# A change to a kernel

A Trainium2 kernel in raw Bass. Each change is traced through the code before it is run; then its result is given, and at the end why.

## The inputs

From the reference program:

~~~python
kernel_name = 'mk_vit_tower_cls_d1_tok_img1024_r4_cda388'
~~~

The reference program's inputs, by name, type and shape:

~~~text
x: float32 [32, 3, 96, 96]
cls_tok: float32 [1, 1, 256]
L0_tok_W: float32 [256, 768]
L0_tok_b: float32 [256]
L0_attn_Wq: float32 [256, 256]
L0_attn_Wk: float32 [256, 256]
L0_attn_Wv: float32 [256, 256]
L0_attn_Wo: float32 [256, 256]
L0_attn_bo: float32 [256]
L0_attn_betas: float32 [1, 4, 1, 1]
L0_attn_mem: float32 [4, 64, 64]
L0_attn_z: float32 [4, 64, 1]
L0_ffn_shared_w1: float32 [1024, 256]
L0_ffn_shared_w2: float32 [256, 1024]
L0_ffn_experts_w1: float32 [8, 1024, 256]
L0_ffn_experts_w2: float32 [8, 256, 1024]
L0_ffn_gate_w: float32 [8, 256]
~~~

## The kernel

This version passes the check below. Parts that the changes do not touch are left out, as marked.

~~~python
from contextlib import ExitStack
import concourse.bass as bass
from concourse import mybir
ALU = mybir.AluOpType
ACT = mybir.ActivationFunctionType
F32 = mybir.dt.float32
F16 = mybir.dt.float16
U32 = mybir.dt.uint32
I32 = mybir.dt.int32
AX_X = mybir.AxisListType.X
P = 128
IMAGES, SEQ, D = 32, 37, 256
PER_TILE = 3
T = PER_TILE * SEQ
NT = -(-IMAGES // PER_TILE)
TOKENS = IMAGES * SEQ
LAST = TOKENS - (NT - 1) * T
HEADS, HD = 4, 64
KC = D // P
PATCH = 768
PC = PATCH // P
EXPERTS, HIDDEN = 8, 1024
HC = HIDDEN // P
SLOT_TILES = (2 * TOKENS + EXPERTS * (P - 1)) // P
EPS = 1e-5
ROUND = 1.5 * 2.0 ** 23
X_SCALE, W_SCALE, H_SCALE, G_SCALE = 64.0, 64.0, 16.0, 2.0 ** 14
CHUNK = 1024
CHUNKS = 4
EW = CHUNKS * 2 * CHUNK
STAGES = 6
EARLY = 4
RING = 5
def build(nc, patches, w_embed, embed_bias, w_qk, w_v, w_o, out_bias, betas, mem, z, w_ffn, w_gate,
          ident, ident16, causal, before, valid, token_id, dummy_id, lower, iota, steps, out):
    x_rows = nc.dram_tensor("x_rows", [NT * T, 2 * D], F16, kind="Internal").ap()
    with ExitStack() as ctx:
        def sb(name, shape, dt=F32):
            return ctx.enter_context(nc.sbuf_tensor(name, shape, dt))
        def sem(name):
            return ctx.enter_context(nc.semaphore(name))
        bank = [ctx.enter_context(nc.psum_tensor(f"bank{i}", [P, 512], F32)) for i in range(8)]
# ... lines 43 to 63 left out
        def part(*dims):
            n = 1
            for d in dims:
                n *= d
            ap = space[:, used[0]:used[0] + n]
            used[0] += n
            assert used[0] <= (EXPERTS + 1 - EARLY) * EW // 2
            if len(dims) == 2:
                return ap.rearrange("p (a b) -> p a b", b=dims[1])
            if len(dims) == 3:
                return ap.rearrange("p (a b c) -> p a b c", b=dims[1], c=dims[2])
            return ap
# ... lines 76 to 222 left out
        def staged(eng, c):
            eng.wait_ge(stage_in[c % STAGES], 16 * (c // STAGES + 1))
        NCHUNK = (EXPERTS + 1) * CHUNKS
        FRONT_CHUNKS = EARLY * CHUNKS
        STEPS = NT + 5
        def chunks_at(step):
            first, last = 1, STEPS - 1
            if not first <= step < last:
                return range(0)
            return range(FRONT_CHUNKS * (step - first) // (last - first),
                         FRONT_CHUNKS * (step + 1 - first) // (last - first))
        LATE_SHARED = [0] + [1] * 10
        LATE_SLOT = [2, 2, 2, 1, 1, 1, 1]
        LATE_COUNTS = LATE_SHARED + LATE_SLOT
        assert FRONT_CHUNKS + sum(LATE_COUNTS) == NCHUNK
        def late_at(n):
            if n >= len(LATE_COUNTS):
                return range(0)
            first = FRONT_CHUNKS + sum(LATE_COUNTS[:n])
            return range(first, first + LATE_COUNTS[n])
        def wait_split(eng, chunks):
            eng.wait_ge(w_lo, chunks)
        def pair_of(c, w):
            both = weights[:, bass.ds(2 * CHUNK * c, 2 * CHUNK)]
            return both.rearrange("p (g w d) -> p g w d", w=2, d=D)[:, :, w]
        def hi_of(c):
            return pair_of(c, 0)
        def lo_of(c):
            return pair_of(c, 1)
        def staged_of(c):
            return stage[:, c % STAGES].rearrange("p (g d) -> p g d", d=D)
        def w_rows(c):
            return w_ffn[c // CHUNKS, :, CHUNK * (c % CHUNKS):CHUNK * (c % CHUNKS + 1)]
# ... lines 256 to 259 left out
            def load_chunk(c):
                last = c - STAGES
                if last >= 0:
                    wait_split(sp, last + 1)
                sp.dma_start(stage[:, c % STAGES], w_rows(c)).then_inc(stage_in[c % STAGES], 16)
            def load_patches(t):
                if t >= 2:
                    sp.wait_ge(embed_ready, t - 1)
                sp.dma_start(s_patch[:, t % 2].rearrange("p a b -> p (a b)"),
                             patches[t]).then_inc(patches_in[t % 2], 16)
# ... lines 270 to 305 left out
        def _(pe):
# ... lines 307 to 323 left out
            def turn_prob(t):
                pe.wait_ge(prob_ready, t + 1)
                if t >= 1:
                    pe.wait_ge(prob_t_ready, t)
                for hd in range(HEADS):
                    mm = nc.tensor.transpose(bank[2][0:T, hd * T:(hd + 1) * T],
                                             prob[0:T, t % 2, hd * T:(hd + 1) * T], s_id[0:T, 0:T])
                mm.then_inc(prob_turned, 1)
            def turn_attn(t):
                pe.wait_ge(attn_ready, t + 1)
                if t >= 1:
                    pe.wait_ge(attn_t_ready, t)
                if t >= 2:
                    pe.wait_ge(x2_t_ready, t - 1)
                for k in range(KC):
                    mm = nc.tensor.transpose(bank[3][:, k * T:(k + 1) * T],
                                             attn[0:T, t % 2, k * P:(k + 1) * P], s_id[0:T, 0:T])
                mm.then_inc(attn_turned, 1)
            def turn_xln(t):
                pe.wait_ge(xln_ready, t + 1)
                if t == 0:
                    pe.wait_ge(consts_in, 5 * 16)
                if t >= 1:
                    pe.wait_ge(xln_t_ready, t)
                if t >= 3:
                    pe.wait_ge(dens_ready, t - 2)
                for k in range(KC):
                    mm = nc.tensor.transpose(bank[1][:, k * T:(k + 1) * T],
                                             xln[0:T, t % 2, k * P:(k + 1) * P], s_id[0:T, 0:T])
                mm.then_inc(xln_turned, 1)
            def embed(t):
                if t == 0:
                    pe.wait_ge(embed_in, 16)
                pe.wait_ge(patches_in[t % 2], 16 * (t // 2 + 1))
                if t >= 5:
                    pe.wait_ge(h2_ready, t - 4)
                if t >= 1:
                    pe.wait_ge(h_ready, t)
                for k in range(PC):
                    mm = nc.tensor.matmul(bank[4][0:T, 0:D], s_patch[:, t % 2, k], s_we[:, k],
                                          start=(k == 0), stop=(k == PC - 1))
                mm.then_inc(embed_ready, 1)
            def turn_rows(t):
                pe.wait_ge(row_lo_ready, t + 1)
                pe.wait_ge(attn_t_ready, min(t + 2, NT))
                if t >= 1:
                    pe.wait_ge(x2_t_ready, t)
                for q in range(4):
                    mm = nc.tensor.transpose(bank[3][:].bitcast(F16)[:, q * 128:q * 128 + T],
                                             rows[0:T, t, q * P:(q + 1) * P], id16[0:T, 0:T])
                mm.then_inc(x2_turned, 1)
            def project(t):
                pe.wait_ge(xln_t_ready, t + 1)
                if t >= 1:
                    pe.wait_ge(qk_copied, t)
                for o in range(4):
                    for k in range(KC):
                        mm = nc.tensor.matmul(bank[5][:, o * T:(o + 1) * T], s_wqk[:, k, o],
                                              xln_t[:, t % 2, k], start=(k == 0), stop=(k == KC - 1))
                mm.then_inc(qk_ready, 1)
                if t >= 1:
                    pe.wait_ge(v_copied, t)
                if t >= 5:
                    pe.wait_ge(top_done, t - 4)
                for k in range(KC):
                    mm = nc.tensor.matmul(bank[6][0:T, 0:D], xln_t[:, t % 2, k], s_wv[:, k],
                                          start=(k == 0), stop=(k == KC - 1))
                mm.then_inc(v_ready, 1)
            def mix_values(t):
                pe.wait_ge(prob_t_ready, t + 1)
                pe.wait_ge(v_copied, t + 1)
                pe.wait_ge(sq_ready, t + 1)
                pe.wait_ge(prob_ready, min(t + 2, NT))
                for hd in range(HEADS):
                    nc.tensor.matmul(bank[7][0:T, hd * HD:(hd + 1) * HD],
                                     prob_t[0:T, t % 2, hd * T:(hd + 1) * T],
                                     v[0:T, t % 3, hd * HD:(hd + 1) * HD], start=True, stop=True)
                for k in range(KC):
                    nc.tensor.matmul(bank[7][0:T, D + k * P:D + (k + 1) * P], sq[:, t % 3, k],
                                     s_mem[:, k], start=True, stop=True)
                pe.wait_ge(xln_t_ready, min(t + 3, NT))
                for k in range(KC):
                    mm = nc.tensor.matmul(bank[1][0:T, 2 * k:2 * k + 2], sq[:, t % 3, k],
                                          s_z[:, k], start=True, stop=True)
                mm.then_inc(mixed_ready, 1)
            def project_out(t):
                pe.wait_ge(attn_t_ready, t + 1)
                pe.wait_ge(h_ready, min(t + 5, NT))
                if t >= 1:
                    pe.wait_ge(h2_ready, t)
                for k in range(KC):
                    mm = nc.tensor.matmul(bank[4][0:T, D:2 * D], attn_t[:, t % 2, k], s_wo[:, k],
                                          start=(k == 0), stop=(k == KC - 1))
                mm.then_inc(wo_ready, 1)
            def logits(t):
                pe.wait_ge(x2_t_ready, t + 1)
                if t == 0:
                    pe.wait_ge(gate_pair_ready, 1)
                pe.wait_ge(v_copied, min(t + 5, NT))
                if t >= 1:
                    pe.wait_ge(top_done, t)
                turned = x2_t[:, t % 2].bitcast(F16)
                prods = [(0, 0), (0, 1), (1, 0)]
                for k in range(KC):
                    for n, (a, b) in enumerate(prods):
                        q = 2 * a + k
                        mm = nc.tensor.matmul(bank[6][0:T, D:D + EXPERTS], turned[:, q * T:(q + 1) * T],
                                              gate_pair[:, k, b], start=(k == 0 and n == 0),
                                              stop=(k == KC - 1 and n == 2))
                mm.then_inc(logits_ready, 1)
            for s in range(STEPS):
                if 0 <= s - 3 < NT:
                    turn_prob(s - 3)
                if 0 <= s - 1 < NT:
                    turn_xln(s - 1)
                if s < NT:
                    embed(s)
                if 0 <= s - 4 < NT:
                    turn_attn(s - 4)
                if 0 <= s - 2 < NT:
                    scores(s - 2)
                if 0 <= s - 1 < NT:
                    project(s - 1)
                if 0 <= s - 4 < NT:
                    project_out(s - 4)
                if 0 <= s - 5 < NT:
                    turn_rows(s - 5)
                if 0 <= s - 3 < NT:
                    mix_values(s - 3)
                if 0 <= s - 5 < NT:
                    logits(s - 5)
            def ranks():
                pe.wait_ge(members_ready, 1)
                pe.wait_ge(route_in, 7 * 16)
                pe.wait_ge(ones_ready, 1)
                flat = bank[7][0:T, 0:(NT + 1) * 8]
                nc.tensor.matmul(flat, s_before[0:T, :], member[0:T].rearrange("p a b -> p (a b)"),
                                 start=True, stop=False)
                for t in range(NT):
                    later = flat[:, (t + 1) * 8:].rearrange("p (a b) -> p a b", b=8)
                    src = member[0:T, t:t + 1, :].broadcast_to([T, NT - t, 8])
                    mm = nc.tensor.matmul(later, ones[0:T, :], src, start=False, stop=(t == NT - 1))
                mm.then_inc(ranks_ready, 1)
            def inverse():
                pe.wait_ge(tables_ready, 1)
                pe.wait_ge(tile_values_ready, 1)
                for a in range(2 * NT):
                    mm = nc.tensor.matmul(bank[7][:, 0:5 * SLOT_TILES], in_row[0:T, a],
                                          in_tile[0:T, a].rearrange("p c b -> p (c b)"),
                                          start=(a == 0), stop=(a == 2 * NT - 1))
                mm.then_inc(inverse_ready, 1)
            def turn(n, b, src, m):
                for q in range(4):
                    mm = nc.tensor.transpose(bank[4][:].bitcast(F16)[:, q * P:q * P + m],
                                             src[0:m, q * P:(q + 1) * P], id16[0:m, 0:m])
                mm.then_inc(x_turned, 1)
            def up(n, b, m, base):
                pe.wait_ge(x_t_ready, n + 1)
                for half_ in range(2):
                    for c in range(4):
                        o = bank[2 * b + half_][:, c * P:c * P + m]
                        col = (4 * half_ + c) * P
                        for k in range(KC):
                            for w, x in ((0, 0), (0, 1), (1, 0)):
                                mm = nc.tensor.matmul(
                                    o, weights[:, bass.ds(base + 2 * k * CHUNK + 2 * (col - col % D)
                                                          + w * D + col % D, P)],
                                    x_t[:, b, (2 * x + k) * P:(2 * x + k) * P + m],
                                    start=(k == 0 and w + x == 0), stop=(k == 1 and w == 1))
                    mm.then_inc(hid_ready, 1)
            def down(n, b, m, base):
                for c in range(HC):
                    if c % 4 == 0:
                        pe.wait_ge(lo_ready, 2 * n + c // 4 + 1)
                    at = base + 2 * KC * CHUNK + c * 2 * D
                    nc.tensor.matmul(bank[5 + b][0:m, :], hid_hi[:, b, c * P:c * P + m],
                                     weights[:, bass.ds(at, 2 * D)], start=(c == 0), stop=False)
                    mm = nc.tensor.matmul(bank[5 + b][0:m, 0:D], hid_lo[:, b, c * P:c * P + m],
                                          weights[:, bass.ds(at, D)], start=False, stop=(c == HC - 1))
                mm.then_inc(y_ready, 1)
            pe.wait_ge(h2_ready, NT)
            turn(0, 0, rows[:, 0], T)
            pe.wait_ge(attn_ready, NT)
            pe.wait_ge(x2_t_ready, NT)
            wait_split(pe, CHUNKS)
            up(0, 0, T, 0)
            ranks()
            turn(1, 1, rows[:, 1], T)
            up(1, 1, T, 0)
            turn(2, 0, rows[:, 2], T)
            down(0, 0, T, 0)
            def shared_pair(n):
                for b in range(2):
                    up(n + b, b, T, 0)
                    turn(n + b + 1, 1 - b, rows[:, bass.ds(n + b + 1, 1)].rearrange("p a b -> p (a b)"), T)
                    down(n + b - 1, 1 - b, T, 0)
            with pe.Fori(1, 3) as i:
                shared_pair(2 * i)
            inverse()
            with pe.Fori(3, (NT - 1) // 2) as i:
                shared_pair(2 * i)
            up(NT - 1, 0, T, 0)
            def expert(j):
                return pe.value_load(expert_of[0:1, bass.ds(j, 1)], min_val=EW, max_val=EXPERTS * EW)
            def rows_of(j, r, quad):
                pe.wait_ge(slot_rows_in[r], 16 * (quad + 1))
                turn(NT + j, (NT + r) % 2, slot_rows[:, r], P)
            rows_of(0, 0, 0)
            down(NT - 2, 1, T, 0)
            pe.wait_ge(experts_known, 1)
            wait_split(pe, 2 * CHUNKS)
            up(NT, NT % 2, P, expert(0))
            rows_of(1, 1, 0)
            down(NT - 1, 0, T, 0)
            def slot_step(j, r, quad_next, last_expert):
                this_expert = expert(j)
                if j < EXPERTS:
                    wait_split(pe, (j + 2) * CHUNKS)
                up(NT + j, (NT + r) % 2, P, this_expert)
                if quad_next is not None:
                    rows_of(j + 1, (r + 1) % 4, quad_next)
                down(NT + j - 1, (NT + r + 1) % 2, P, last_expert)
                return this_expert
            last = expert(0)
            for j in range(1, SLOT_TILES):
                last = slot_step(j, j % 4, (j + 1) // 4 if j + 1 < SLOT_TILES else None, last)
            down(NT + SLOT_TILES - 1, (NT + SLOT_TILES - 1) % 2, P, last)
        @block.scalar
        def _(act):
            def exps(t):
                act.wait_ge(max_ready, t + 1)
                if t >= 2:
                    act.wait_ge(prob_turned, t - 1)
                for hd in range(HEADS):
                    src = bank[7 * (hd % 2)][0:T, (hd // 2) * T:(hd // 2 + 1) * T]
                    top_ = 2 * (hd % 2) + hd // 2
                    last = nc.scalar.activation(prob[0:T, t % 2, hd * T:(hd + 1) * T], src, ACT.Exp,
                                                bias=neg_max[0:T, t % 2, top_:top_ + 1],
                                                accum_out=mix[0:T, t % 4, HEADS + hd:HEADS + hd + 1])
                last.then_inc(prob_ready, 1)
            def copy_xln_t(t):
                act.wait_ge(xln_turned, t + 1)
                if t >= 2:
                    act.wait_ge(v_ready, t - 1)
                nc.scalar.copy(xln_t[:, t % 2].rearrange("p a b -> p (a b)"),
                               bank[1][:, 0:KC * T]).then_inc(xln_t_ready, 1)
            def copy_prob_t(t):
                act.wait_ge(prob_turned, t + 1)
                if t >= 2:
                    act.wait_ge(mixed_ready, t - 1)
                nc.scalar.copy(prob_t[0:T, t % 2], bank[2][0:T, 0:HEADS * T]).then_inc(prob_t_ready, 1)
            def copy_attn_t(t):
                act.wait_ge(attn_turned, t + 1)
                if t >= 2:
                    act.wait_ge(wo_ready, t - 1)
                nc.scalar.copy(attn_t[:, t % 2].rearrange("p a b -> p (a b)"),
                               bank[3][:, 0:KC * T]).then_inc(attn_t_ready, 1)
            def copy_x2_t(t):
                act.wait_ge(x2_turned, t + 1)
                if t >= 2:
                    act.wait_ge(logits_ready, t - 1)
                nc.scalar.copy(x2_t[:, t % 2].bitcast(F16).rearrange("p (a b) -> p a b", b=T),
                               bank[3][:].bitcast(F16)[:, 0:512].rearrange("p (a b) -> p a b", b=128)[:, :, 0:T]
                               ).then_inc(x2_t_ready, 1)
            def copy_qkv(t):
                act.wait_ge(qk_ready, t + 1)
                if t >= 2:
                    act.wait_ge(scores_ready, t - 1)
                nc.scalar.copy(qk_t[:, t % 2].rearrange("p a b -> p (a b)"),
                               bank[5][:, 0:4 * T]).then_inc(qk_copied, 1)
                act.wait_ge(v_ready, t + 1)
                if t >= 3:
                    act.wait_ge(mixed_ready, t - 2)
                nc.scalar.copy(v[0:T, t % 3], bank[6][0:T, 0:D]).then_inc(v_copied, 1)
            def tanh_q(t):
                act.wait_ge(q_min_ready, t + 1)
                nc.scalar.activation(q_min[:, t % 2].rearrange("p a b -> p (a b)"),
                                     q_min[:, t % 2].rearrange("p a b -> p (a b)"),
                                     ACT.Tanh, scale=0.5).then_inc(q_tanh_ready, 1)
            def split_hi(c):
                staged(act, c)
                nc.scalar.mul(hi_of(c), staged_of(c), W_SCALE).then_inc(w_hi, 1)
            def norm1(t):
                act.wait_ge(rstd1, t + 1)
                if t >= 2:
                    act.wait_ge(xln_turned, t - 1)
                nc.scalar.activation(xln[0:T, t % 2], h[0:T, t % RING], ACT.Identity,
                                     scale=rstd[0:T, t % 2:t % 2 + 1],
                                     bias=shift[0:T, t % 2:t % 2 + 1]).then_inc(xln_ready, 1)
            def norm2(t):
                act.wait_ge(rstd2, t + 1)
                if t >= 2:
                    act.wait_ge(row_lo_ready, t - 1)
                at = slice(2 + t % 2, 3 + t % 2)
                for dst in (xln2[0:T, t % 2], rows[0:T, t, 0:D]):
                    last = nc.scalar.activation(dst, h2[0:T, t % 4], ACT.Identity, scale=rstd[0:T, at],
                                                bias=shift[0:T, at])
                last.then_inc(row_hi_ready, 1)
            def exp_gap(t):
                act.wait_ge(gap_ready, t + 1)
                nc.scalar.activation(gate_gap[0:T, 1, t:t + 1], gate_gap[0:T, 0, t:t + 1],
                                     ACT.Exp).then_inc(gap_exp, 1)
            for s in range(STEPS):
                if s == 2:
                    act.wait_ge(attn_in, 7 * 16)
                    nc.scalar.activation(keep[0:T, HEADS:], s_beta[0:T], ACT.Exp,
                                         scale=-1.0).then_inc(beta_exp, 1)
                    nc.scalar.mul(gate_pair[:, :, 0], s_wg, W_SCALE).then_inc(gate_hi, 1)
                if 0 <= s - 3 < NT:
                    copy_prob_t(s - 3)
                if 0 <= s - 1 < NT:
                    copy_xln_t(s - 1)
                if 0 <= s - 4 < NT:
                    copy_attn_t(s - 4)
                if 0 <= s - 2 < NT:
                    exps(s - 2)
                if 0 <= s - 1 < NT:
                    copy_qkv(s - 1)
                    tanh_q(s - 1)
                if 0 <= s - 5 < NT:
                    copy_x2_t(s - 5)
                if s < NT:
                    norm1(s)
                if 0 <= s - 4 < NT:
                    norm2(s - 4)
                if 0 <= s - 5 < NT:
                    exp_gap(s - 5)
                for c in chunks_at(s):
                    split_hi(c)
            def copy_x_t(n, b, m, first=False):
                act.wait_ge(x_turned, n + 1)
                if not first:
                    act.wait_ge(hid_ready, 2 * n - 2)
                v_ = bank[4][:].bitcast(F16)[:, 0:4 * P].rearrange("p (a b) -> p a b", b=P)
                d_ = x_t[:, b].rearrange("p (a b) -> p a b", b=P)
                nc.scalar.copy(d_[:, :, 0:m], v_[:, :, 0:m]).then_inc(x_t_ready, 1)
            def silu(n, b, m, first=False):
                for half_ in range(2):
                    act.wait_ge(hid_ready, 2 * n + half_ + 1)
                    if not first:
                        act.wait_ge(lo_ready, 2 * n + half_ - 1)
                    d_ = act_out[:, half_].rearrange("p (a b) -> p a b", b=P)[:, :, 0:m]
                    s_ = bank[2 * b + half_][:].rearrange("p (a b) -> p a b", b=P)[:, :, 0:m]
                    nc.scalar.activation(d_, s_, ACT.Silu,
                                         scale=1.0 / (X_SCALE * W_SCALE)).then_inc(hid_acted, 1)
            copy_x_t(0, 0, T, first=True)
            silu(0, 0, T, first=True)
            copy_x_t(1, 1, T, first=True)
            act.wait_ge(wo_ready, NT)
            act.wait_ge(logits_ready, NT)
            act.wait_ge(row_lo_ready, NT)
            for q in range(4):
                act.wait_ge(h2_stored[q], 16 * len(range(q, NT, 4)))
            def late_hi(n):
                for c in late_at(n):
                    if c == EXPERTS * CHUNKS:
                        act.wait_ge(inverse_ready, 1)
                    split_hi(c)
            for t in range(1, NT - 1):
                silu(t, t % 2, T)
                copy_x_t(t + 1, (t + 1) % 2, T)
                late_hi(t)
            silu(NT - 1, 0, T)
            copy_x_t(NT, 1, P)
            late_hi(NT - 1)
            for j in range(len(LATE_SLOT) + len(LATE_SLOT) % 2):
                silu(NT + j, (NT + j) % 2, P)
                copy_x_t(NT + j + 1, (NT + j + 1) % 2, P)
                late_hi(NT + j)
            with act.Fori(len(LATE_SLOT) // 2 + len(LATE_SLOT) % 2, (SLOT_TILES - 2) // 2) as i:
                for r in range(2):
                    n = 2 * i + r + NT
                    silu(n, (NT + r) % 2, P)
                    copy_x_t(n + 1, (NT + r + 1) % 2, P)
            n = NT + (SLOT_TILES - 2) // 2 * 2
            for n in range(n, NT + SLOT_TILES):
                silu(n, n % 2, P)
                if n + 1 < NT + SLOT_TILES:
                    copy_x_t(n + 1, (n + 1) % 2, P)
        @block.gpsimd
        def _(pool):
            steps_done = [0]
            def link(ins):
                steps_done[0] += 1
                ins.then_inc(pool_step, 1)
                pool.wait_ge(pool_step, steps_done[0])
            def inv_std(t, src, done, slot, scale):
                pool.wait_ge(src, t + 1)
                v_, y_ = var_eps[0:T, slot:slot + 1], rstd[0:T, slot:slot + 1]
                t_ = newton[0:T, slot:slot + 1]
                link(nc.gpsimd.tensor_scalar_add(v_, mv[0:T, slot, 1:2], EPS))
                link(nc.gpsimd.tensor_tensor(y_, v_, half[0:T, 0:1], ALU.pow))
                link(nc.gpsimd.tensor_tensor(t_, y_, y_, ALU.mult))
                link(nc.gpsimd.tensor_tensor(t_, t_, v_, ALU.mult))
                link(nc.gpsimd.tensor_scalar(t_, t_, -0.5 * scale, 1.5 * scale, ALU.mult, ALU.add))
                link(nc.gpsimd.tensor_tensor(y_, y_, t_, ALU.mult))
                nc.gpsimd.tensor_scalar(shift[0:T, slot:slot + 1], y_, mv[0:T, slot, 0:1], -1.0,
                                        ALU.mult, ALU.mult).then_inc(done, 1)
            def q_terms(t):
                pool.wait_ge(q_tanh_ready, t + 1)
                if t >= 1:
                    pool.wait_ge(sq_ready, t)
                nc.gpsimd.tensor_scalar(q_num, q_min[:, t % 2], 1.0, 1.0, ALU.mult, ALU.add)
                nc.gpsimd.tensor_scalar(q_den, q_min[:, t % 2], -1.0, 1.0, ALU.mult,
                                        ALU.add).then_inc(q_terms_ready, 1)
# ... lines 729 to 745 left out
            def gather(j):
                if j >= 4:
                    pool.wait_ge(x_turned, NT + j - 3)
                nc.gpsimd.indirect_dma_start(
                    out=slot_rows[:, j % 4], out_offset=None, in_=x_rows,
                    in_offset=bass.IndirectOffsetOnAxis(ap=gather_id[:, j:j + 1], axis=0)
                ).then_inc(slot_rows_in[j % 4], 16)
# ... lines 753 to 788 left out
        def _(dve):
            steps_done = [0]
            def link(ins):
                steps_done[0] += 1
                ins.then_inc(dve_step, 1)
                dve.wait_ge(dve_step, steps_done[0])
            def max_score(t):
                dve.wait_ge(scores_ready, t + 1)
                for odd in range(2):
                    last = nc.vector.tensor_reduce(
                        neg_max[0:T, t % 2, 2 * odd:2 * odd + 2],
                        bank[7 * odd][0:T, 0:2 * T].rearrange("p (a b) -> p a b", b=T), AX_X, ALU.max,
                        negate=True)
                last.then_inc(max_ready, 1)
            def layer_stats(src, slot, done):
                link(nc.vector.bn_stats(stats[0:T, slot // 2], src))
                nc.vector.bn_aggr(mv[0:T, slot], stats[0:T, slot // 2]).then_inc(done, 1)
            def embed_h(t):
                dve.wait_ge(embed_ready, t + 1)
                nc.vector.tensor_tensor(h[0:T, t % RING], bank[4][0:T, 0:D], s_eb[0:T],
                                        ALU.add).then_inc(h_ready, 1)
                dve.wait_ge(h_ready, t + 1)
                layer_stats(h[0:T, t % RING], t % 2, stats1)
            def min_q(t):
                dve.wait_ge(qk_copied, t + 1)
                nc.vector.tensor_scalar(q_min[:, t % 2], qk_t[:, t % 2, 0:2], 0.0, None,
                                        ALU.min).then_inc(q_min_ready, 1)
            def finish_sq(t):
                dve.wait_ge(q_terms_ready, t + 1)
                link(nc.vector.reciprocal(q_den, q_den))
                link(nc.vector.tensor_tensor(q_den, q_num, q_den, ALU.mult))
                if t >= 3:
                    dve.wait_ge(mixed_ready, t - 2)
                nc.vector.scalar_tensor_tensor(out=sq[:, t % 3], in0=qk_t[:, t % 2, 0:2], scalar=0.0,
                                               in1=q_den, op0=ALU.max, op1=ALU.add).then_inc(sq_ready, 1)
            def heads(ap):
                return ap.rearrange("p (a b) -> p a b", b=HD)
            def per_head(ap):
                return ap.rearrange("p (a b) -> p a b", b=1).broadcast_to([T, HEADS, HD])
# ... lines 828 to 844 left out
            def residual(t):
                dve.wait_ge(wo_ready, t + 1)
                dve.wait_ge(h_bo_ready, t + 1)
                if t >= 4:
                    dve.wait_ge(row_hi_ready, t - 3)
                    dve.wait_ge(h2_stored[t % 4], 16 * (t // 4))
                nc.vector.tensor_tensor(h2[0:T, t % 4], bank[4][0:T, D:2 * D], h_bo[0:T, t % RING],
                                        ALU.add).then_inc(h2_ready, 1)
                dve.wait_ge(h2_ready, t + 1)
                layer_stats(h2[0:T, t % 4], 2 + t % 2, stats2)
            def row_lo(t):
                dve.wait_ge(row_hi_ready, t + 1)
                nc.vector.tensor_tensor(rows[0:T, t, D:2 * D], xln2[0:T, t % 2], rows[0:T, t, 0:D],
                                        ALU.subtract).then_inc(row_lo_ready, 1)
            logit = sb("logit", [P, 8])
            def top2(t):
                dve.wait_ge(logits_ready, t + 1)
                link(nc.vector.tensor_scalar(logit[0:T], bank[6][0:T, D:D + EXPERTS],
                                             1.0 / (X_SCALE * W_SCALE), None, ALU.mult))
                link(nc.vector.max(top[0:T, t], logit[0:T]))
                nc.vector.max_index(top_at[0:T, t], top[0:T, t], logit[0:T]).then_inc(top_done, 1)
                nc.vector.tensor_tensor(gate_gap[0:T, 0, t:t + 1], top[0:T, t, 1:2], top[0:T, t, 0:1],
                                        ALU.subtract).then_inc(gap_ready, 1)
            def split_lo(c):
                dve.wait_ge(w_hi, c + 1)
                nc.vector.scalar_tensor_tensor(out=lo_of(c), in0=staged_of(c), scalar=W_SCALE,
                                               in1=hi_of(c), op0=ALU.mult,
                                               op1=ALU.subtract).then_inc(w_lo, 1)
            dve.wait_ge(consts_in, 5 * 16)
            for s in range(STEPS):
                if s == 3:
                    dve.wait_ge(attn_in, 7 * 16)
                    dve.wait_ge(beta_exp, 1)
                    link(nc.vector.tensor_scalar(keep[0:T, 0:HEADS], keep[0:T, HEADS:], 1.0, None, ALU.add))
                    link(nc.vector.reciprocal(keep[0:T, 0:HEADS], keep[0:T, 0:HEADS]))
                    nc.vector.tensor_scalar(keep[0:T, HEADS:], keep[0:T, 0:HEADS], -1.0, 1.0, ALU.mult,
                                            ALU.add)
                    dve.wait_ge(gate_hi, 1)
                    nc.vector.scalar_tensor_tensor(out=gate_pair[:, :, 1], in0=s_wg, scalar=W_SCALE,
                                                   in1=gate_pair[:, :, 0], op0=ALU.mult,
                                                   op1=ALU.subtract).then_inc(gate_pair_ready, 1)
                if s < NT:
                    embed_h(s)
                if 0 <= s - 2 < NT:
                    max_score(s - 2)
                for c in chunks_at(s - 1):
                    split_lo(c)
                if 0 <= s - 1 < NT:
                    min_q(s - 1)
                if 0 <= s - 4 < NT:
                    residual(s - 4)
                if 0 <= s - 3 < NT:
                    combine(s - 3)
                if 0 <= s - 5 < NT:
                    top2(s - 5)
                if 0 <= s - 1 < NT:
                    finish_sq(s - 1)
                if 0 <= s - 4 < NT:
                    row_lo(s - 4)
            def over(ap, *dims):
                return ap.broadcast_to([T, *dims])
            dve.wait_ge(route_in, 7 * 16)
            dve.wait_ge(top_done, NT)
            link(nc.vector.tensor_copy(top_f[0:T].rearrange("p k t -> p t k"), top_at[0:T, :, 0:2]))
            for k in range(2):
                link(nc.vector.tensor_tensor(
                    pick[0:T, k], over(s_iota[0:T, 0:8].rearrange("p (a b) -> p a b", a=1), NT, 8),
                    over(top_f[0:T, k].rearrange("p (a b) -> p a b", b=1), NT, 8), ALU.is_equal))
            link(nc.vector.tensor_tensor(prod[0:T, 0], pick[0:T, 0], pick[0:T, 1], ALU.add))
            link(nc.vector.memset(member[0:T, NT:NT + 1], 0.0))
            nc.vector.tensor_tensor(member[0:T, 0:NT], prod[0:T, 0],
                                    over(s_valid[0:T].rearrange("p (a b) -> p a b", b=1), NT, 8),
                                    ALU.mult).then_inc(members_ready, 1)
            def find_slots():
                dve.wait_ge(gap_exp, NT)
                link(nc.vector.tensor_scalar(gates[0:T, 1], gate_gap[0:T, 1], 1.0, None, ALU.add))
                link(nc.vector.reciprocal(gates[0:T, 0], gates[0:T, 1]))
                link(nc.vector.tensor_tensor(gates[0:T, 1], gates[0:T, 0], gate_gap[0:T, 1], ALU.mult))
                dve.wait_ge(ranks_ready, 1)
                link(nc.vector.tensor_copy(rank[0:T], bank[7][0:T, 0:(NT + 1) * 8].rearrange(
                    "p (a b) -> p a b", b=8)))
                link(nc.vector.tensor_tensor(
                    tiles_cmp[0:T], over(rank[0:T, NT].rearrange("p (a b) -> p a b", b=1), 8, 10),
                    over(s_steps[0:T].rearrange("p (a b) -> p a b", a=1), 8, 10), ALU.is_gt))
                link(nc.vector.tensor_reduce(tiles_of[0:T, 0], tiles_cmp[0:T], AX_X, ALU.add))
                link(nc.vector.tensor_tensor(
                    tri[0:T], over(tiles_of[0:T, 0].rearrange("p (a b) -> p a b", a=1), 8, 8),
                    s_lower[0:T], ALU.mult))
                link(nc.vector.tensor_reduce(tiles_of[0:T, 1], tri[0:T], AX_X, ALU.add))
                link(nc.vector.tensor_tensor(tiles_of[0:T, 2], tiles_of[0:T, 1], tiles_of[0:T, 0], ALU.add))
                link(nc.vector.tensor_scalar(tiles_of[0:T, 1], tiles_of[0:T, 1], float(P), None, ALU.mult))
                link(nc.vector.tensor_tensor(
                    rank[0:T, 0:NT], rank[0:T, 0:NT],
                    over(tiles_of[0:T, 1].rearrange("p (a b) -> p a b", a=1), NT, 8), ALU.add))
                for k in range(2):
                    link(nc.vector.tensor_tensor(prod[0:T, k], rank[0:T, 0:NT], pick[0:T, k], ALU.mult))
                for k in range(2):
                    link(nc.vector.tensor_reduce(slot_f[0:T, 0, k * NT:(k + 1) * NT], prod[0:T, k], AX_X,
                                                 ALU.add))
                link(nc.vector.tensor_scalar(slot_f[0:T, 1], slot_f[0:T, 0], 1.0 / P, -63.5 / P,
                                             ALU.mult, ALU.add))
                link(nc.vector.tensor_scalar(slot_f[0:T, 1], slot_f[0:T, 1], ROUND, -ROUND, ALU.add,
                                             ALU.add))
                link(nc.vector.scalar_tensor_tensor(out=slot_f[0:T, 2], in0=slot_f[0:T, 1],
                                                    scalar=-float(P), in1=slot_f[0:T, 0], op0=ALU.mult,
                                                    op1=ALU.add))
                for k in range(2):
                    half_ = slot_f[0:T, 1, k * NT:(k + 1) * NT]
                    link(nc.vector.scalar_tensor_tensor(out=half_, in0=half_, scalar=1.0,
                                                        in1=s_valid[0:T], op0=ALU.add, op1=ALU.mult))
                link(nc.vector.tensor_tensor(
                    end_cmp[0:T], over(tiles_of[0:T, 2].rearrange("p (a b) -> p a b", a=1), SLOT_TILES, 8),
                    over(s_iota[0:T, 0:SLOT_TILES].rearrange("p (a b) -> p a b", b=1), SLOT_TILES, 8),
                    ALU.is_le))
                link(nc.vector.tensor_reduce(exp_f[0:T, 0], end_cmp[0:T], AX_X, ALU.add))
                link(nc.vector.tensor_scalar(exp_f[0:T, 1], exp_f[0:T, 0], EXPERTS - 1.0, 1.0, ALU.min,
                                             ALU.add))
                nc.vector.tensor_scalar(expert_of[0:T], exp_f[0:T, 1], float(EW), None,
                                        ALU.mult).then_inc(experts_known, 1)
            def fill_tiles():
                link(nc.vector.tensor_scalar(gate_rest[0:T], gates[0:T], G_SCALE, None, ALU.mult))
                for q in range(3):
                    link(nc.vector.tensor_copy(gate_parts[0:T, q], gate_rest[0:T]))
                    if q < 2:
                        link(nc.vector.tensor_tensor(gate_rest[0:T], gate_rest[0:T], gate_parts[0:T, q],
                                                     ALU.subtract))
                one = in_tile[0:T, :, 4]
                nc.vector.tensor_tensor(
                    one, over(s_iota[0:T, 1:SLOT_TILES + 1].rearrange("p (a b) -> p a b", a=1),
                              2 * NT, SLOT_TILES),
                    over(slot_f[0:T, 1].rearrange("p (a b) -> p a b", b=1), 2 * NT, SLOT_TILES),
                    ALU.is_equal).then_inc(tile_hots_ready, 1)
            def fill_rows(k):
                at = slice(k * NT, (k + 1) * NT)
                last = nc.vector.tensor_tensor(
                    in_row[0:T, at], over(s_iota[0:T].rearrange("p (a b) -> p a b", a=1), NT, P),
                    over(slot_f[0:T, 2, at].rearrange("p (a b) -> p a b", b=1), NT, P), ALU.is_equal)
                if k:
                    last.then_inc(tables_ready, 1)
                else:
                    link(last)
            def slot_tables():
                dve.wait_ge(inverse_ready, 1)
                n = SLOT_TILES
                link(nc.vector.tensor_scalar(vacant[:], bank[7][:, 4 * n:5 * n], -1.0, 1.0, ALU.mult,
                                             ALU.add))
                nc.vector.tensor_copy(gather_id[:], bank[7][:, 0:n])
                nc.vector.scalar_tensor_tensor(out=add_id[:], in0=vacant[:], scalar=s_dummy[:, 0:1],
                                               in1=bank[7][:, 0:n], op0=ALU.mult,
                                               op1=ALU.add).then_inc(slots_known, 1)
                link(nc.vector.tensor_reduce(
                    gate_sum[:], bank[7][:, n:4 * n].rearrange("p (a b) -> p b a", b=n), AX_X, ALU.add))
                link(nc.vector.tensor_scalar(slot_gate[:], gate_sum[:],
                                             1.0 / (G_SCALE * H_SCALE * W_SCALE), None, ALU.mult))
            def split_hidden(n, b, m, first=False):
                for half_ in range(2):
                    dve.wait_ge(hid_acted, 2 * n + half_ + 1)
                    if not first and half_ == 0:
                        dve.wait_ge(y_ready, n - 1)
                    src = act_out[:, half_].rearrange("p (a b) -> p a b", b=P)[:, :, 0:m]
                    def four(ap):
                        return ap[:, b, half_ * 512:half_ * 512 + 512].rearrange(
                            "p (a b) -> p a b", b=P)[:, :, 0:m]
                    nc.vector.tensor_scalar(four(hid_hi), src, H_SCALE, None, ALU.mult).then_inc(hi_ready, 1)
                    dve.wait_ge(hi_ready, 2 * n + half_ + 1)
                    nc.vector.scalar_tensor_tensor(out=four(hid_lo), in0=src, scalar=H_SCALE,
                                                   in1=four(hid_hi), op0=ALU.mult,
                                                   op1=ALU.subtract).then_inc(lo_ready, 1)
            def output(n, b, m, dst, scale):
                dve.wait_ge(y_ready, n + 1)
                nc.vector.tensor_scalar(dst, bank[5 + b][0:m, 0:D], scale, None,
                                        ALU.mult).then_inc(y_half, 1)
                dve.wait_ge(y_half, n + 1)
                nc.vector.scalar_tensor_tensor(out=dst, in0=bank[5 + b][0:m, D:2 * D], scalar=scale,
                                               in1=dst, op0=ALU.mult, op1=ALU.add).then_inc(y_scaled, 1)
            def shared_y(t):
                if t >= 3:
                    dve.wait_ge(shared_out[t % 3], 16 * (t // 3))
                output(t, t % 2, T, y[0:T, t % 3], 1.0 / (H_SCALE * W_SCALE))
            def late_lo(n):
                for c in late_at(n):
                    split_lo(c)
            split_hidden(0, 0, T, first=True)
            dve.wait_ge(dummy_out, 16)
            find_slots()
            for t in range(1, NT):
                split_hidden(t, t % 2, T, first=(t == 1))
                shared_y(t - 1)
                if t == 2:
                    fill_tiles()
                if t in (3, 4):
                    fill_rows(t - 3)
                if t == 5:
                    slot_tables()
                late_lo(t)
            def slot_y(j, b):
                output(NT + j, b, P, y[:, b], slot_gate[:, bass.ds(j, 1)])
            split_hidden(NT, NT % 2, P)
            shared_y(NT - 1)
            late_lo(NT)
            split_hidden(NT + 1, (NT + 1) % 2, P)
            late_lo(NT + 1)
            for q in range(3):
                dve.wait_ge(shared_out[q], 16 * len(range(q, NT, 3)))
            slot_y(0, NT % 2)
            split_hidden(NT + 2, NT % 2, P)
            slot_y(1, (NT + 1) % 2)
            late_lo(NT + 2)
            def slot_step(j, r):
                split_hidden(NT + j, (NT + r) % 2, P)
                dve.wait_ge(added, 16 * (j - 2))
                slot_y(j - 1, (NT + r + 1) % 2)
            for j in range(3, 7):
                slot_step(j, j % 4)
                late_lo(NT + j)
            SLOT_LOOP = (SLOT_TILES - 3) // 4
            with dve.Fori(1, SLOT_LOOP) as i:
                for r in range(3, 7):
                    slot_step(4 * i + r, r % 4)
            for j in range(4 * SLOT_LOOP + 3, SLOT_TILES):
                slot_step(j, j % 4)
            dve.wait_ge(added, 16 * (SLOT_TILES - 2))
            slot_y(SLOT_TILES - 1, (NT + SLOT_TILES - 1) % 2)
def kernel(x, cls_tok, L0_tok_W, L0_tok_b, L0_attn_Wq, L0_attn_Wk, L0_attn_Wv, L0_attn_Wo, L0_attn_bo,
           L0_attn_betas, L0_attn_mem, L0_attn_z, L0_ffn_shared_w1, L0_ffn_shared_w2,
           L0_ffn_experts_w1, L0_ffn_experts_w2, L0_ffn_gate_w):
    import ml_dtypes
    import numpy as np
    import concourse.bacc as bacc
    from concourse.bass_utils import run_bass_kernel_spmd
    f32 = np.float32
    def fold(w):
        k, n = w.shape
        return w.reshape(k // P, P, n).transpose(1, 0, 2).reshape(P, -1)
    px = np.asarray(x).reshape(IMAGES, 3, 6, 16, 6, 16).transpose(0, 2, 4, 1, 3, 5).reshape(IMAGES, 36, PATCH)
    padded = np.zeros((NT * PER_TILE, SEQ, PATCH), f32)
    padded[:IMAGES, 1:] = px
    patches = padded.reshape(NT, T, PC, P).transpose(0, 3, 2, 1).reshape(NT, P, PC * T)
    eb = np.concatenate([np.asarray(cls_tok).reshape(1, D), np.broadcast_to(L0_tok_b, (SEQ - 1, D))])
    embed_bias = np.concatenate([eb] * PER_TILE)
    wq, wk = np.asarray(L0_attn_Wq).T, np.asarray(L0_attn_Wk).T
    w_qk = np.concatenate([wq, wk], axis=1)
    mem = np.zeros((P, KC, P), f32)
    z = np.zeros((P, KC, 2), f32)
    for hd in range(HEADS):
        at = slice(HD * (hd % 2), HD * (hd % 2) + HD)
        mem[at, hd // 2, at] = L0_attn_mem[hd]
        z[at, hd // 2, hd % 2] = np.asarray(L0_attn_z)[hd, :, 0]
    w1 = np.concatenate([np.asarray(L0_ffn_shared_w1)[None], np.asarray(L0_ffn_experts_w1)])
    w2 = np.concatenate([np.asarray(L0_ffn_shared_w2)[None], np.asarray(L0_ffn_experts_w2)])
    n = EXPERTS + 1
    w1 = w1.transpose(0, 2, 1).reshape(n, KC, P, HIDDEN).transpose(0, 2, 1, 3).reshape(n, P, KC * HIDDEN)
    w2 = w2.transpose(0, 2, 1).reshape(n, HC, P, D).transpose(0, 2, 1, 3).reshape(n, P, HC * D)
    tok = np.arange(T)
    same = tok[:, None] // SEQ == tok[None, :] // SEQ
    causal = np.where(same & (tok[None, :] <= tok[:, None]), 0.0, -1e30)
    causal = np.concatenate([causal, causal], axis=1).astype(ml_dtypes.bfloat16)
    dummy_id = (TOKENS + np.arange(P, dtype=f32))[:, None]
    token_id = (np.arange(NT)[None, :] * T + tok[:, None]).astype(f32)
    valid = (token_id < TOKENS).astype(f32)
    steps = (P * np.arange(10)).astype(f32)
    steps[0] = -1.0
    ins = dict(
        patches=patches, w_embed=fold(np.asarray(L0_tok_W).T), embed_bias=embed_bias, w_qk=fold(w_qk),
        w_v=fold(np.asarray(L0_attn_Wv).T), w_o=fold(np.asarray(L0_attn_Wo).T),
        out_bias=np.broadcast_to(L0_attn_bo, (T, D)),
        betas=np.broadcast_to(np.asarray(L0_attn_betas).reshape(1, HEADS), (T, HEADS)),
        mem=mem.reshape(P, -1), z=z.reshape(P, -1), w_ffn=np.concatenate([w1, w2], axis=2),
        w_gate=fold(np.asarray(L0_ffn_gate_w).T),
        ident=np.eye(P, dtype=f32), ident16=np.eye(P, dtype=np.float16), causal=causal,
        before=(tok[:, None] < tok[None, :]).astype(np.float16), valid=valid, token_id=token_id,
        dummy_id=dummy_id,
        lower=np.broadcast_to((np.arange(8)[None, :] < np.arange(8)[:, None]).astype(f32), (T, 8, 8)),
        iota=np.broadcast_to(np.arange(P, dtype=f32), (P, P)), steps=np.broadcast_to(steps, (T, len(steps))))
    nc = bacc.Bacc("TRN2", target_bir_lowering=False, num_devices=1)
    arrays, args = {}, {}
    for name, a in ins.items():
        a = np.ascontiguousarray(a)
        arrays[f"in_{name}"] = a
        args[name] = nc.dram_tensor(f"in_{name}", a.shape, mybir.dt.from_np(a.dtype), kind="ExternalInput").ap()
    out = nc.dram_tensor("out_rows", (TOKENS + P, D), F32, kind="ExternalOutput").ap()
    build(nc, **args, out=out)
    r = run_bass_kernel_spmd(nc, [arrays], core_ids=[0])
    return r.results[0]["out_rows"][:TOKENS].reshape(IMAGES, SEQ, D)
~~~

## The check

Each version is built for the chip and then run in the instruction-level simulator with its race detector on. The run must end, and the outputs must be finite and agree with the reference within bounds. A version can fail by a data race, a semaphore race, a deadlock, NaN or inf, wrong values, a read of memory that it has not written, or a refusal by the build. The simulator fills memory that was never written with NaN and refuses most reads of bytes that still belong to an earlier tile.

## Change 1, to the kernel above

~~~diff
--- before.py
+++ after.py
@@ -517,10 +517,10 @@
                     up(n + b, b, T, 0)
                     turn(n + b + 1, 1 - b, rows[:, bass.ds(n + b + 1, 1)].rearrange("p a b -> p (a b)"), T)
                     down(n + b - 1, 1 - b, T, 0)
-            with pe.Fori(1, 3) as i:
+            with pe.Fori(1, 4) as i:
                 shared_pair(2 * i)
             inverse()
-            with pe.Fori(3, (NT - 1) // 2) as i:
+            for i in range(4, (NT - 1) // 2):
                 shared_pair(2 * i)
             up(NT - 1, 0, T, 0)
             def expert(j):
@@ -1034,7 +1034,7 @@
                     fill_tiles()
                 if t in (3, 4):
                     fill_rows(t - 3)
-                if t == 5:
+                if t == 7:
                     slot_tables()
                 late_lo(t)
             def slot_y(j, b):
~~~

### Trace

1. The diff has three places.
   - The first tensor loop becomes `pe.Fori(1, 4)`. It touches banks 0-6, `x_turned`, `hid_ready`, `y_ready`.
   - The second loop becomes the Python loop `range(4, (NT - 1) // 2)`, so `inverse()` (bank 7, `in_row`, `in_tile`, `inverse_ready`) moves later.
   - On the vector queue `slot_tables()` moves from t == 5 to t == 7. It touches bank 7, `gather_id`, `add_id`, `slot_gate`, `slots_known`.

2. Constants: IMAGES 32 and PER_TILE 3 give NT = 11 and T = 111. (NT - 1)//2 = 5. SLOT_TILES = (2368 + 1016)//128 = 26.

3. Are all tiles still covered? Before, the pairs were n = 2, 4, then inverse, then 6, 8. Now they are n = 2, 4, 6, then inverse, then 8 from range(4, 5). Each pair issues up(n), turn(n+1), down(n-1), up(n+1), turn(n+2), down(n). The last pair gives up 8, turn 9, down 7, up 9, turn 10, down 8. Then come `up(NT - 1, ...)` and `down(NT - 2, ...)`. The sequence of ups, turns and downs is unchanged.

4. Is the unrolled body legal? i is a plain integer, so `bass.ds(n + b + 1, 1)` receives 9 and 10, inside the 11 tiles of `rows`. `bass.ds(2 * CHUNK * c, ...)` already takes integers. Waits such as `pe.wait_ge(x_t_ready, n + 1)` become constants. The operands keep their shapes.

5. Can the vector queue at t = 7 hold back what the tensor queue needs before inverse? The last tensor work before it is down(6), waiting for `lo_ready` up to 2*6 + 1 + 1 = 14, reached by split_hidden(6) at t = 6. up(7) waits `x_t_ready` 8, from copy_x_t(7) in the scalar loop at t = 6, which waits `x_turned` 8 and `hid_ready` 12; both are earlier on the tensor queue. turn(8) has no wait. No arrow leads back to slot_tables.

6. Can the vector queue reach slot_tables? split_hidden(7) waits `hid_acted` 15 and 16 (silu(7), fed by up(7)) and `y_ready` 6 (down(5)). shared_y(6) waits `y_ready` 7, from down(6), and `shared_out[0]` at 32. All tensor sources precede inverse. inverse waits `tables_ready`, set by fill_rows(1) at t = 4, and `tile_values_ready`, which follows `tile_hots_ready` from t = 2. Leaving slot_tables at t = 5 would also have been live; at 7 it matches the new place exactly.

7. The `shared_out` increments and the remaining Pool program are in left-out lines. Whether a store of tile 3 sits behind a wait on `slots_known` cannot be read, so a cycle there is not shown by the printed code.

8. Bank 7: ranks writes it, and `rank` is copied in find_slots before fill_rows raises `tables_ready`, so inverse cannot overwrite early. No later printed up, turn or down uses bank 7: up uses 0-3, turn 4, down 5 and 6. slot_tables waits `inverse_ready` 1 on the matmul itself; the Trainium skill's PSUM page says increments attached to the engine instruction fire on its completion. The first matmul starts the group, and 130 fp32 columns fit one bank.

9. Do late weight chunks overwrite the tables before inverse reads them? LATE_COUNTS puts one chunk at each of n = 1..10 (16..25), then 26-27, 28-29, 30-31 at n = 11, 12, 13, and chunk 32 at n = 14. split_hi(32) is preceded by `act.wait_ge(inverse_ready, 1)`. Before the moved inverse, the scalar queue can get through late_hi(7), chunk 22; silu(8) needs `hid_ready` 17 from after inverse. Before, the limit was chunk 20. The tables' placement is left out, but this explicit guard at 32 matches tables in the last expert's region, still protected.

10. slot_tables' scratch: silu(9) needs `lo_ready` 17, from split_hidden(8) after slot_tables, so only chunks up to 23 can come before it. A clash would need `vacant`, `gate_sum` or `s_dummy` in chunks 22-23; no printed line places them there.

11. Stage ring: late_lo(7) now follows slot_tables. Chunk 22 needs its load, which needs `w_lo` 17, reached by late_lo(1). The delay at t = 7 closes no cycle.

12. Consumers: `rows_of(0, 0, 0)` waits `slot_rows_in[0]`, and gathers need `slots_known`, raised at t = 7, before tile 10. slot_y(0) reads `slot_gate` on the same queue; the final write goes through `link`, which waits. `expert(0)` depends on find_slots, which has not moved.

13. Weighing: the riskiest moved access is the bank 7 read in slot_tables, closed by `dve.wait_ge(inverse_ready, 1)`; the table reads rest on the chunk-32 wait. Residual doubt lies in the unseen stores and placement. The forecast is a pass.

Verdict before the run: it passes the check (chance of passing: 86 in 100).

### Result

The version passed the check. It also gave the right result on a Trainium2 chip.

## Why change 1 passed

A near version deadlocked:

~~~text
DeadlockException: Deadlock detected!
simulate(): machine quiescent with 27 timeline(s) still parked — deadlock:
  core 0 I-10498: parked on SemWait { wait: SyncWait { sync_type: semaphore, id: 182, ant_name: Some("lo_ready"), wait_mode: sem_ge_imm, wait_value: Some(13), wait_reg: None }, receive_overhead_ns: 8 }
  core 0 I-11115: parked on SemWait { wait: SyncWait { sync_type: semaphore, id: 185, ant_name: Some("y_scaled"), wait_mode: sem_ge_imm, wait_value: Some(6), wait_reg: None }, receive_overhead_ns: 8 }
[cut]
~~~

From that version to this one:

~~~diff
--- before.py
+++ after.py
@@ -1035,5 +1035,5 @@
                 if t in (3, 4):
                     fill_rows(t - 3)
-                if t == 5:
+                if t == 7:
                     slot_tables()
                 late_lo(t)
~~~

The move could most easily have broken in the order between two queues. With `with pe.Fori(1, 4) as i:` the tensor queue issues up(6), down(5), up(7) and down(6) before `inverse()`. down(6) runs `pe.wait_ge(lo_ready, 2 * n + c // 4 + 1)`, first for 13 and then for 14. Those counts come from split_hidden(6), in the vector trip t = 6.

slot_tables opens with `dve.wait_ge(inverse_ready, 1)`. With `if t == 7:` it stands after split_hidden(6), so down(6) can finish, and its place after `shared_y(t - 1)` is reached with `y_ready` 7, which down(6) also supplies.

The near version differs only in `if t == 5:`. Its vector queue stops at `inverse_ready` with `lo_ready` at 12, and the tensor queue stops before `inverse()` with `lo_ready` needed at 13. The message agrees: it shows a wait parked on `lo_ready`, `wait_value: Some(13)`. It does not name the queue, and silu(7) on the scalar queue also waits for `lo_ready` 13; the lines on `inverse_ready` are not among those printed. The wait for `y_scaled` 6 is likely a dependent of the same cycle, since shared_y(4) leaves 5 and shared_y(5) comes at t = 6.

The original kernel was protected because its `pe.Fori(1, 3)` put down(4) last before `inverse()`, needing only `lo_ready` 10, given at t = 4. The rule comes from the code's in-order queues, and the message confirms it.

The trace in hindsight. The forecast was right. Step 5 decided it: down(6) needs `lo_ready` 14, reached at t = 6, before slot_tables at t = 7.

Step 6 is false at "Leaving slot_tables at t = 5 would also have been live": down(6) first needs `lo_ready` 13, only 12 is posted by the end of split_hidden(5), and the near version deadlocked there.

The doubt of step 7 about left-out stores is settled: no cycle arose in this run. Step 10 rested on unseen placement; no race was reported, and the chip gave the right result. Step 12 rested on left-out lines for the gathers' wait on `slots_known`.

To carry over. When a producer is moved later on one in-order queue, list every wait issued before its new place and check that the other queue posts those counts before it blocks on the producer. Here that means comparing the last `down` before `inverse()` with the vector trip that holds `slot_tables()`.
